# A change to a kernel

A Trainium2 kernel in Tile for eight cores. Each change is traced through the code before it is run; then its result is given, and at the end why.

## The inputs

From the reference program:

~~~python
kernel_name = 'mk_adj_ffn_d1_adj_r2_58df77'
~~~

The reference program's inputs, by name, type and shape, before any split over the cores:

~~~text
x: bfloat16 [3327, 256]
adj: bfloat16 [3327, 3327]
L0_gnn_W: bfloat16 [4, 64, 64]
L0_gnn_V: bfloat16 [4, 2, 64, 1]
L0_gnn_enc_bn_gamma: bfloat16 [256]
L0_gnn_enc_bn_beta: bfloat16 [256]
L0_gnn_enc_mlp_W: bfloat16 [256, 256]
L0_gnn_enc_mlp_b: bfloat16 [256]
L0_gnn_enc_mlp_bn_gamma: bfloat16 [256]
L0_gnn_enc_mlp_bn_beta: bfloat16 [256]
L0_gnn_dec_mlp_W: bfloat16 [256, 256]
L0_gnn_dec_mlp_b: bfloat16 [256]
L0_gnn_dec_mlp_bn_gamma: bfloat16 [256]
L0_gnn_dec_mlp_bn_beta: bfloat16 [256]
L0_ffn_Wg: bfloat16 [256, 8]
L0_ffn_bg: bfloat16 [8]
L0_ffn_W1: bfloat16 [8, 256, 1024]
L0_ffn_b1: bfloat16 [8, 1024]
L0_ffn_W2: bfloat16 [8, 1024, 256]
L0_ffn_b2: bfloat16 [8, 256]
~~~

## The kernel

This version passes the check below.

~~~python
import concourse.bass as bass
import concourse.tile as tile
from concourse import mybir
dt = mybir.dt
ALU = mybir.AluOpType
AF = mybir.ActivationFunctionType
BF, F32 = dt.bfloat16, dt.float32
N, F, H = 3327, 256, 4
NT = 26
L = 416
E = 8
FF = 1024
GROUPS = [list(range(8))]
ITS = [(0, 128), (128, 128), (256, 128), (384, 32)]
def input_shard_spec():
    return {}
def kernel(tc, ins, outs):
    nc = tc.nc
    V, S, G, T = nc.vector, nc.scalar, nc.gpsimd, nc.tensor
    out = outs[0]
    pid = nc.partition_id()
    i0 = pid * 384
    c0 = nc.s_assert_within(3072 + 32 * pid - (pid // 4), 3072, 3295,
                            skip_runtime_bounds_check_because="pid is in range(8)")
    x, adj = ins["x"], ins["adj"]
    from contextlib import ExitStack
    es = ExitStack()
    with es:
        es.enter_context(nc.allow_low_precision(reason="bf16 intermediates"))
        cst = es.enter_context(tc.sbuf_pool(name="cst", bufs=1))
        sm = es.enter_context(tc.sbuf_pool(name="sm", bufs=1))
        big = es.enter_context(tc.sbuf_pool(name="big", bufs=1))
        W1 = big.tile([128, E, 2, FF], BF, name="W1")
        Pg = tc.tile_pool(name="Pp", bufs=1, side="right")
        Pp = Pg.__enter__()
        P = Pp.tile([128, NT, H, L], BF, name="P")
        W2a = big.tile([128, 4, 8, F], BF, name="W2a")
        XA = [big.tile([128, NT, 128], BF, name=f"XA{c}") for c in range(2)]
        p0 = tc.sbuf_pool(name="p0", bufs=1)
        p0p = p0.__enter__()
        p00 = tc.sbuf_pool(name="p00", bufs=1)
        p00p = p00.__enter__()
        xl = cst.tile([128, 4, F], BF, name="xl")
        nc.sync.dma_start(out=xl[:, 0:3, :], in_=x[bass.ds(i0, 384), :].rearrange("(k p) f -> p k f", p=128))
        nc.sync.dma_start(out=xl[0:32, 3, :], in_=x[bass.ds(c0, 32), :])
        def load_adj(a, b):
            nc.sync.dma_start_transpose(out=P[:, a:b, 0, 0:384], in_=adj[bass.ds(i0, 384), a * 128:b * 128])
            nc.sync.dma_start_transpose(out=P[:, a:b, 0, 384:416], in_=adj[bass.ds(c0, 32), a * 128:b * 128])
        Wn = p0p.tile([128, 2, 64], BF, name="Wn")
        nc.scalar.dma_start(out=Wn[:], in_=ins["L0_gnn_W"].rearrange("(c r) d e -> (r d) c e", r=2))
        Vr = p00p.tile([128, 2, 2, 64], BF, name="Vr")
        Vv = ins["L0_gnn_V"].rearrange("(c r) w e o -> r c w (e o)", r=2)
        for r in range(2):
            nc.scalar.dma_start(out=Vr[64 * r:64 * r + 64], in_=Vv[r].unsqueeze(0).to_broadcast([64, 2, 2, 64]))
        names = ["enc_bn_gamma", "enc_bn_beta", "enc_mlp_b", "enc_mlp_bn_gamma", "enc_mlp_bn_beta",
                 "dec_mlp_b", "dec_mlp_bn_gamma", "dec_mlp_bn_beta"]
        rows = p0p.tile([128, 128], BF, name="rows")
        We = p0p.tile([128, 2, F], BF, name="We")
        Wd = p0p.tile([128, 2, F], BF, name="Wd")
        Wg = cst.tile([128, 2, E], BF, name="Wg")
        bgb = cst.tile([128, E], BF, name="bgb")
        b2 = cst.tile([E, F], BF, name="b2")
        ident = cst.tile([128, 128], BF, name="ident")
        inv256 = p0p.tile([128, 128], BF, name="inv256")
        Wf = p00p.tile([128, 2, 8], F32, name="Wf")
        Wbd = p0p.tile([128, 2, 128], BF, name="Wbd")
        zero = p0p.tile([128, 128], BF, name="zero")
        i256 = cst.tile([128, 1], BF, name="i256")
        mhalf = cst.tile([128, 32], F32, name="mhalf")
        ones1 = cst.tile([128, 1], BF, name="ones1")
        flags = cst.tile([128, 8], F32, name="flags")
        cnt = cst.tile([128, 1], F32, name="cnt")
        stl = sm.tile([128, 4, 6], F32, name="stl")
        mvl = sm.tile([128, 4, 2], F32, name="mvl")
        warm = sm.tile([128, 4], F32, name="warm")
        warmb = cst.tile([128, L], BF, name="warmb")
        V.memset(warmb[:], 0.0)
        def rsqrt(dst, src_var, eps):
            V.tensor_scalar(dst, src_var, eps, None, ALU.add)
            G.tensor_tensor(dst, dst, mhalf[:, 0:dst.shape[1]], op=ALU.pow)
        with tc.psum_pool(name="acc", bufs=1) as accp:
            acc = [accp.tile([128, 512], F32, name=f"acc{c}") for c in range(2)]
            sums = accp.tile([128, 4, H], F32, name="sums")
            ps = tc.psum_pool(name="ps", bufs=2)
            psp = ps.__enter__()
            order = tc.manual_schedule(engines={nc.tensor.engine, nc.vector.engine, nc.scalar.engine})
            order.__enter__()
            G.memset(ident[:], 0.0)
            G.affine_select(out=ident[:], in_=ident[:], compare_op=ALU.not_equal, fill=1.0,
                            base=0, pattern=[[-1, 128]], channel_multiplier=1)
            G.memset(Wbd[:], 0.0)
            V.memset(Wf[:], 0.0)
            V.memset(inv256[:], 1.0 / 256)
            V.memset(mvl[:], 1.0)
            V.memset(zero[:], 0.0)
            G.memset(i256[:], 1.0 / 256)
            G.memset(mhalf[:], -0.5)
            G.memset(ones1[:], 1.0)
            V.memset(flags[:], 1.0)
            V.memset(flags[:, 4:5], 0.0)
            V.memset(rows[:], 0.0)
            V.memset(warm[:], 0.0)
            for c in range(2):
                for r in range(2):
                    q = slice(64 * r, 64 * r + 64)
                    G.tensor_copy(Wbd[q, c, r * 64:r * 64 + 64], Wn[q, c, :])
            prod = p00p.tile([128, 2, 2, 64], F32, name="prod")
            wvf = p00p.tile([128, 2, 2], F32, name="wvf")
            for w in range(2):
                V.tensor_tensor(prod[:, :, w, :], Wn[:], Vr[:, :, w, :], op=ALU.mult)
            V.reduce_sum(wvf[:], prod[:], axis=mybir.AxisListType.X)
            for r in range(2):
                for c in range(2):
                    q = slice(64 * r, 64 * r + 64)
                    V.tensor_copy(Wf[q, c, 2 * c + r:8:4], wvf[q, c, :])
            Wfb = p00p.tile([128, 2, 8], BF, name="Wfb")
            V.tensor_copy(Wfb[:], Wf[:])
            xlT = cst.tile([128, 2, L], BF, name="xlT")
            tpl = [psp.tile([128, 512], BF, name=f"tpl{c}", tag="a") for c in range(2)]
            for c in range(2):
                for k, (l0, n) in enumerate(ITS):
                    T.transpose(tpl[c][:, l0:l0 + n], xl[:n, k, c * 128:(c + 1) * 128], ident[:n, :n])
                S.copy(xlT[:, c, :], tpl[c][:, 0:L])
            mwf = psp.tile([128, 8], F32, name="mwf", tag="b")
            for c in range(2):
                T.matmul(mwf[:], lhsT=inv256[:], rhs=Wfb[:, c, :], start=(c == 0), stop=(c == 1))
            for k, (l0, n) in enumerate(ITS):
                V.bn_stats(stl[:n, k, :], xl[:n, k, :])
            for k, (l0, n) in enumerate(ITS):
                V.bn_aggr(mvl[:n, k, :], stl[:n, k, :])
            rsl = sm.tile([128, 4], F32, name="rsl")
            tml = sm.tile([128, 4], F32, name="tml")
            V.tensor_scalar(tml[:], mvl[:, :, 1], 1e-5, None, ALU.add)
            S.sqrt(tml[:], tml[:])
            S.activation(warm[:], warm[:], AF.Tanh)
            Wfc = p00p.tile([128, 2, 2, 8], BF, name="Wfc")
            V.tensor_tensor(Wf[:], Wf[:], mwf[:].unsqueeze(1).to_broadcast([128, 2, 8]), op=ALU.subtract)
            V.tensor_copy(Wfc[:, 0], Wf[:])
            V.tensor_tensor(Wfc[:, 1], Wf[:], Wfc[:, 0], op=ALU.subtract)
            V.reciprocal(rsl[:], tml[:])
            fps = psp.tile([128, 4, 8], F32, name="fps", tag="b")
            for k, (l0, n) in enumerate(ITS):
                for i in range(4):
                    T.matmul(fps[:n, k, :], lhsT=xlT[:, i // 2, l0:l0 + n], rhs=Wfc[:, i % 2, i // 2, :],
                             start=(i == 0), stop=(i == 3))
            mw = psp.tile([128, F], F32, name="mw", tag="b")
            for c in range(2):
                T.matmul(mw[:, c * 128:c * 128 + 128], lhsT=inv256[:], rhs=Wbd[:, c, :], start=True, stop=True)
            fl = sm.tile([128, 2, 4, H], F32, name="fl")
            f1h = sm.tile([128, 4, H], BF, name="f1h")
            kn = ((slice(0, 3), 128), (slice(3, 4), 32))
            for kk, n in kn:
                V.tensor_tensor(fl[:n, 1, kk, :], fps[:n, kk, 4:8],
                                rsl[:n, kk].unsqueeze(2).to_broadcast([n, kk.stop - kk.start, H]), op=ALU.mult)
            F2 = sm.tile([128, NT, H], F32, name="F2")
            F2c = sm.tile([32, 8, H], F32, name="F2c")
            with tc.collective(replica_groups=GROUPS, shared_outs=[F2[:, 0:24, :], F2c[:]], sems=1) as cc:
                (r1,) = cc.sems
                i1 = cc.remote_dma_broadcast_einops(F2[:, 0:24, :], fl[:, 1, 0:3, :], remote_sem=r1, repeat="R p k f -> S p (R k) f")
                i1 += cc.remote_dma_broadcast_einops(F2c[:], fl[0:32, 1, 3, :], remote_sem=r1, repeat="R p f -> S p R f")
                cc.wait_inc(r1, i1, acquire=[F2[:, 0:24, :], F2c[:]])
            for kk, n in kn:
                V.tensor_tensor(f1h[:n, kk, :], fps[:n, kk, 0:4],
                                rsl[:n, kk].unsqueeze(2).to_broadcast([n, kk.stop - kk.start, H]), op=ALU.mult)
            F1b = p0p.tile([128, H, L], BF, name="F1b")
            for h in range(H):
                f1p = psp.tile([128, L], F32, name="f1p", tag="a")
                for k, (l0, n) in enumerate(ITS):
                    T.matmul(f1p[:, l0:l0 + n], lhsT=f1h[:n, k, h:h + 1].to_broadcast([n, 128]), rhs=ident[:n, :n],
                             start=True, stop=True)
                (S.copy if h % 2 else V.tensor_copy)(F1b[:, h, :], f1p[:])
            load_adj(0, 4)
            load_adj(4, 10)
            load_adj(10, 25)
            nc.sync.dma_start_transpose(out=P[:, 25:26, 0, 0:384], in_=adj[bass.ds(i0, 384), 3199:3327])
            nc.sync.dma_start_transpose(out=P[:, 25:26, 0, 384:416], in_=adj[bass.ds(c0, 32), 3199:3327])
            mws = p0p.tile([128, F], F32, name="mws")
            Wcf = p0p.tile([128, 2, F], F32, name="Wcf")
            Wcen = p0p.tile([128, 2, 2, F], BF, name="Wcen")
            S.copy(mws[:], mw[:])
            for c in range(2):
                o = slice(128 - c * 128, 256 - c * 128)
                q = slice(c * 128, c * 128 + 128)
                S.mul(Wcf[:, c, o], mws[:, o], -1.0)
                G.tensor_tensor(Wcf[:, c, q], Wbd[:, c, :], mws[:, q], op=ALU.subtract)
            XwL = p0p.tile([128, 2, 4, 128], BF, name="XwL")
            def emit_xw(k):
                l0, n = ITS[k]
                xw = psp.tile([128, F], F32, name="xw", tag="b")
                for i in range(4):
                    T.matmul(xw[:n, :], lhsT=xlT[:, i // 2, l0:l0 + n], rhs=Wcen[:, i % 2, i // 2, :],
                             start=(i == 0), stop=(i == 3))
                V.tensor_scalar(XwL[:n, :, k, :], xw[:n, :].rearrange("p (c f) -> p c f", c=2), rsl[:n, k:k + 1], None, ALU.mult)
            p00.__exit__(None, None, None)
            up = tc.sbuf_pool(name="up", bufs=3)
            upp = up.__enter__()
            Us = {}
            def emit_u(t):
                U = Us[t] = upp.tile([128, H, L], BF, name="U")
                for h in range(H):
                    V.tensor_scalar(U[:, h, :], F1b[:, h, :], F2[:, t, h:h + 1], None, ALU.add)
                S.activation(U[:], U[:], AF.Tanh, scale=0.5)
            def emit_exp(t):
                S.activation(Us[t][:], Us[t][:], AF.Exp, scale=0.5)
            def emit_mask(t):
                U = Us.pop(t)
                if t == 25:
                    G.memset(P[0:1, 25, 0, :], 0.0)
                V.tensor_tensor(P[:, t, 1:4], U[:, 1:4], P[:, t, 0:1, :].to_broadcast([128, 3, L]), op=ALU.mult)
                V.tensor_tensor(P[:, t, 0], U[:, 0], P[:, t, 0, :], op=ALU.mult)
            def emit_pe(t):
                for h in range(H):
                    c, r = h // 2, (h % 2) * 64
                    T.matmul(acc[c][r:r + 64, 0:L], lhsT=XA[c][:, t, r:r + 64], rhs=P[:, t, h, :],
                             start=(t == 0), stop=(t == NT - 1))
                for k, (l0, n) in enumerate(ITS):
                    for h in range(H):
                        T.matmul(sums[:n, k, h:h + 1], lhsT=P[:, t, h, l0:l0 + n], rhs=ones1[:],
                                 start=False, stop=(t == NT - 1), skip_group_check=True)
            for c in range(2):
                S.copy(Wcen[:, 0, c], Wcf[:, c, :])
            emit_u(0)
            for c in range(2):
                V.tensor_tensor(Wcen[:, 1, c], Wcf[:, c, :], Wcen[:, 0, c], op=ALU.subtract)
            emit_xw(0)
            emit_xw(1)
            emit_u(1)
            emit_exp(0)
            emit_xw(2)
            emit_xw(3)
            emit_u(2)
            emit_exp(1)
            XwC = [p0p.tile([32, 8, 128], BF, name=f"XwC{c}") for c in range(2)]
            with tc.collective(replica_groups=GROUPS, shared_outs=[XA[c][:, 0:24, :] for c in range(2)] +
                               [XwC[c][:] for c in range(2)], sems=1) as cc:
                (r2,) = cc.sems
                i2 = 0
                for c in range(2):
                    i2 += cc.remote_dma_broadcast_einops(XA[c][:, 0:24, :], XwL[:, c, 0:3, :], remote_sem=r2, repeat="R p k f -> S p (R k) f")
                    i2 += cc.remote_dma_broadcast_einops(XwC[c][:], XwL[0:32, c, 3, :], remote_sem=r2, repeat="R p f -> S p R f")
                cc.wait_inc(r2, i2, acquire=[XA[c][:, 0:24, :] for c in range(2)] + [XwC[c][:] for c in range(2)])
            for R in range(8):
                q = 32 * (R % 4)
                G.tensor_copy(F2[q:q + 32, 24 + R // 4, :], F2c[:, R, :])
                for c in range(2):
                    G.tensor_copy(XA[c][q:q + 32, 24 + R // 4, :], XwC[c][:, R, :])
            for i, n in enumerate(names):
                nc.sync.dma_start(out=rows[2 * i:2 * i + 2, :], in_=ins["L0_gnn_" + n][:].rearrange("(a b) -> a b", b=128))
            nc.sync.dma_start(out=rows[64:128, :], in_=ins["L0_ffn_b1"][:, :].rearrange("e (a b) -> (e a) b", b=128))
            nc.sync.dma_start(out=We[:], in_=ins["L0_gnn_enc_mlp_W"][:, :].rearrange("(a p) f -> p a f", p=128))
            nc.sync.dma_start(out=Wd[:], in_=ins["L0_gnn_dec_mlp_W"][:, :].rearrange("(a p) f -> p a f", p=128))
            nc.sync.dma_start(out=Wg[:], in_=ins["L0_ffn_Wg"][:, :].rearrange("(a p) f -> p a f", p=128))
            nc.sync.dma_start(out=bgb[:], in_=ins["L0_ffn_bg"][:].unsqueeze(0).to_broadcast([128, E]))
            nc.sync.dma_start(out=b2[:], in_=ins["L0_ffn_b2"][:, :])
            prm = cst.tile([128, 128], F32, name="prm")
            nb = cst.tile([128, 4], F32, name="nb")
            WbdT = cst.tile([128, 2, 128], BF, name="WbdT")
            WeT = cst.tile([128, 2, F], BF, name="WeT")
            WdT = cst.tile([128, 2, F], BF, name="WdT")
            Wgb = sm.tile([128, 2, E], F32, name="Wgb")
            Wgc = cst.tile([128, 2, 2, E], BF, name="Wgc")
            zs = sm.tile([128, 2], F32, name="zs")
            benc = sm.tile([128, 2], F32, name="benc")
            cen = sm.tile([128, 2], F32, name="cen")
            by0 = sm.tile([128, 2], F32, name="by0")
            eps5 = cst.tile([128, 1], F32, name="eps5")
            eps6 = cst.tile([128, 1], F32, name="eps6")
            G.memset(eps5[:], 1e-5)
            G.memset(eps6[:], 1e-6)
            def par(n, c):
                i = 2 * names.index(n) + c
                return prm[:, i:i + 1]
            def par2(n):
                i = 2 * names.index(n)
                return prm[:, i:i + 2]
            def prep0():
                V.tensor_copy(cnt[:], flags[:, bass.ds(pid, 1)])
                tp2 = psp.tile([128, 128], BF, name="tp2", tag="a")
                T.transpose(tp2[:], rows[:], ident[:])
                V.tensor_copy(prm[:], tp2[:])
                V.tensor_scalar(nb[:, 2:4], par2("dec_mlp_b"), -1.0, None, ALU.mult)
            def prep1():
                tp = psp.tile([128, 256], BF, name="tp", tag="a")
                for c in range(2):
                    T.transpose(tp[:, c * 128:(c + 1) * 128], Wbd[:, c, :], ident[:])
                V.tensor_copy(WbdT[:].rearrange("p a b -> p (a b)"), tp[:, 0:256])
            def prep2(src, dst):
                tp3 = psp.tile([128, 2, F], BF, name="tp3", tag="a")
                for a in range(2):
                    for c in range(2):
                        T.transpose(tp3[:, c, a * 128:(a + 1) * 128], src[:, a, c * 128:(c + 1) * 128], ident[:])
                V.tensor_copy(dst[:], tp3[:])
            def prep3():
                be1b = sm.tile([128, 2], BF, name="be1b")
                V.tensor_copy(be1b[:], par2("enc_bn_beta"))
                zb = psp.tile([128, 2], F32, name="zb", tag="a")
                for m in range(2):
                    for c in range(2):
                        T.matmul(zb[:, m:m + 1], lhsT=WeT[:, c, m * 128:(m + 1) * 128], rhs=be1b[:, c:c + 1],
                                 start=(c == 0), stop=(c == 1))
                V.tensor_tensor(benc[:], zb[:], par2("enc_mlp_b"), op=ALU.add)
                V.tensor_scalar(nb[:, 0:2], benc[:], -1.0, None, ALU.mult)
                V.tensor_scalar(cen[:], nb[:, 0:2], 0.0, None, ALU.max)
                V.tensor_scalar(zs[:], benc[:], 0.0, None, ALU.min)
                S.activation(zs[:], zs[:], AF.Exp)
            def prep4():
                V.tensor_tensor(cen[:], cen[:], zs[:], op=ALU.add)
                be2b = sm.tile([128, 2], BF, name="be2b")
                V.tensor_copy(be2b[:], par2("enc_mlp_bn_beta"))
                by = psp.tile([128, 2], F32, name="by", tag="a")
                for c in range(2):
                    T.matmul(by[:, c:c + 1], lhsT=WbdT[:, c, :], rhs=be2b[:, c:c + 1], start=True, stop=True)
                V.tensor_copy(by0[:], by[:])
            def prep5():
                mg = psp.tile([128, E], F32, name="mg", tag="a")
                for c in range(2):
                    T.matmul(mg[:], lhsT=inv256[:], rhs=Wg[:, c, :], start=(c == 0), stop=(c == 1))
                V.tensor_tensor(Wgb[:], Wg[:], mg[:].unsqueeze(1).to_broadcast([128, 2, E]), op=ALU.subtract)
                V.tensor_copy(Wgc[:, 0], Wgb[:])
                V.tensor_tensor(Wgc[:, 1], Wgb[:], Wgc[:, 0], op=ALU.subtract)
            preps = {12: prep0, 13: prep1, 14: lambda: prep2(We, WeT), 15: lambda: prep2(Wd, WdT), 16: prep3, 18: prep4, 19: prep5}
            T.matmul(sums[:].rearrange("p a b -> p (a b)"), lhsT=zero[:], rhs=zero[:, 0:16], start=True, stop=False,
                     skip_group_check=True)
            for t in range(NT):
                if 8 <= t < 24:
                    e = (t - 8) // 2
                    if t % 2 == 0:
                        G.tensor_copy(W1[0:1, e, 0, 0:1], P[0:1, t - 1, 0, 0:1])
                        nc.sync.dma_start(out=W1[:, e], in_=ins["L0_ffn_W1"][e].rearrange("(c p) f -> p c f", p=128))
                    elif e < 4:
                        G.tensor_copy(W2a[0:1, e, 0, 0:1], P[0:1, t - 1, 0, 0:1])
                        nc.sync.dma_start(out=W2a[:, e], in_=ins["L0_ffn_W2"][e].rearrange("(m p) f -> p m f", p=128))
                emit_mask(t)
                if t + 3 < NT:
                    emit_u(t + 3)
                if t + 2 < NT:
                    emit_exp(t + 2)
                if t in preps:
                    preps[t]()
                emit_pe(t)
            order.__exit__(None, None, None)
            up.__exit__(None, None, None)
            rec = sm.tile([128, 4, H], F32, name="rec")
            V.memset(rec[:], 1.0)
            V.tensor_scalar(rec[:, 0:3, :], sums[:, 0:3, :], 1e-30, None, ALU.max)
            V.tensor_scalar(rec[0:32, 3, :], sums[0:32, 3, :], 1e-30, None, ALU.max)
            V.reciprocal(rec[:], rec[:])
            rech = sm.tile([128, 2, 4, H], BF, name="rech")
            V.tensor_copy(rech[:, 0], rec[:])
            V.tensor_tensor(rech[:, 1], rec[:], rech[:, 0], op=ALU.subtract)
            Rb = cst.tile([128, 2, L], F32, name="Rb")
            XaT = cst.tile([128, 2, L], F32, name="XaT", tag="hf", bufs=1)
            for c in range(2):
                rbp = psp.tile([128, L], F32, name="rbp", tag="b")
                for k, (l0, n) in enumerate(ITS):
                    for r in range(2):
                        for w in range(2):
                            T.matmul(rbp[64 * r:64 * r + 64, l0:l0 + n],
                                     lhsT=rech[:n, w, k, 2 * c + r:2 * c + r + 1].to_broadcast([n, 64]),
                                     rhs=ident[:n, :n], start=(w == 0), stop=(w == 1))
                S.copy(Rb[:, c, :], rbp[:])
                V.tensor_tensor(XaT[:, c, :], acc[c][:, 0:L], Rb[:, c, :], op=ALU.mult)
            ps.__exit__(None, None, None)
        p0.__exit__(None, None, None)
        late = es.enter_context(tc.sbuf_pool(name="late", bufs=1))
        ps2 = es.enter_context(tc.psum_pool(name="ps2", bufs=1))
        order = tc.manual_schedule(engines={nc.tensor.engine, nc.vector.engine, nc.scalar.engine})
        order.__enter__()
        def keep_warm(n, tag):
            junk = ps2.tile([128, 512], F32, name="junk", tag=tag)
            for _ in range(n):
                T.matmul(junk[:, 0:L], lhsT=ident[:], rhs=warmb[:], start=True, stop=True)
        def load_table(func):
            S.activation(warm[:], warm[:], func)
        def bn_local(st, src, c):
            V.bn_stats(st[:, c, 0:6], src[:, 0:384])
            V.bn_stats(st[:, c, 6:12], src[:, 385:416])
            V.tensor_copy(st[:, c, 13:14], src[:, 384:385])
        def bn_tile(tagn):
            st = sm.tile([128, 2, 15], F32, name="st" + tagn)
            V.memset(st[:, :, 12:15], 0.0)
            for c in range(2):
                V.tensor_copy(st[:, c, 12:13], cnt[:])
            return st
        def bn_exchange(st, tagn):
            al = sm.tile([128, 2, 8, 15], F32, name="al" + tagn)
            with tc.collective(replica_groups=GROUPS, shared_outs=[al[:]], sems=1) as cc:
                (recv,) = cc.sems
                inc = cc.remote_dma_broadcast_einops(al[:], st[:], remote_sem=recv, repeat="R p c f -> S p c R f")
                cc.wait_inc(recv, inc, acquire=[al[:]])
            return al
        def bn_coeffs(al, gname, tagn, on_act):
            mvv = sm.tile([128, 2, 2], F32, name="mvv" + tagn)
            for c in range(2):
                V.bn_aggr(mvv[:, c, :], al[:, c].rearrange("p r f -> p (r f)"))
            sc = sm.tile([128, 2], F32, name="sc" + tagn)
            if on_act:
                S.activation(sc[:], mvv[:, :, 1], AF.Sqrt, bias=eps6[:])
                V.reciprocal(sc[:], sc[:])
            else:
                rsqrt(sc[:], mvv[:, :, 1], 1e-6)
            V.tensor_tensor(sc[:], sc[:], par2(gname), op=ALU.mult)
            return sc, mvv[:, :, 0]
        def bn_mean(sc, mv, tagn):
            sm_ = sm.tile([128, 2], F32, name="smn" + tagn)
            V.tensor_tensor(sm_[:], sc[:], mv, op=ALU.mult)
            return sm_
        def matvec(WT, xb, mps, c):
            for m in range(2):
                for mp in mps[m]:
                    T.matmul(mp[:], lhsT=WT[:, c, m * 128:(m + 1) * 128], rhs=xb[:, c, :], start=(c == 0), stop=(c == 1))
        def two_banks(tag, bufs):
            return [ps2.tile([128, L], F32, name="zz", tag=tag, bufs=bufs) for _ in range(2)]
        def exps(z, bias):
            ex = late.tile([128, L], F32, name="ex", tag="ex", bufs=2)
            S.activation(ex[:], z, AF.Exp, bias=bias)
            return ex
        st1 = bn_tile("1")
        st2_ = bn_tile("2")
        st3 = bn_tile("3")
        load_table(AF.Sqrt)
        for c in range(2):
            bn_local(st1, XaT[:, c, :], c)
        keep_warm(13, "gacc1")
        al1 = bn_exchange(st1, "1")
        sc1, mv1 = bn_coeffs(al1, "enc_bn_gamma", "1", True)
        load_table(AF.Exp)
        ncp = sm.tile([128, 2], F32, name="ncp")
        Xn = late.tile([128, 2, L], BF, name="Xn", tag="xb", bufs=2)
        Xr = late.tile([128, 2, L], F32, name="Xr", tag="xr", bufs=1)
        zz = [two_banks("mp", 4) for m in range(2)]
        for c in range(2):
            V.tensor_scalar(Xn[:, c, :], XaT[:, c, :], mv1[:, c:c + 1], sc1[:, c:c + 1], ALU.subtract, ALU.mult)
            matvec(WeT, Xn, zz, c)
        sm1 = bn_mean(sc1, mv1, "1")
        V.scalar_tensor_tensor(ncp[:], cen[:], -1.0, sm1[:], ALU.mult, ALU.subtract)
        for c in range(2):
            V.tensor_scalar(Xr[:, c, :], XaT[:, c, :], sc1[:, c:c + 1], ncp[:, c:c + 1], ALU.mult, ALU.add)
        keep_warm(4, "gacc1")
        exx = [exps(zz[m][0][:], benc[:, m:m + 1]) for m in range(2)]
        h2b = late.tile([128, 2, L], BF, name="h2b")
        hN = late.tile([128, 2, 4, 128], BF, name="hN")
        for c in range(2):
            rr = late.tile([128, L], F32, name="rr", tag="rr", bufs=2)
            V.scalar_tensor_tensor(rr[:], zz[c][1][:], nb[:, c:c + 1], Xr[:, c, :], ALU.max, ALU.add)
            V.scalar_tensor_tensor(h2b[:, c, :], exx[c][:], 1.0, rr[:], ALU.min, ALU.add)
            tn = ps2.tile([128, 4, 128], BF, name="tn", tag="tn", bufs=2)
            for k, (l0, n) in enumerate(ITS):
                T.transpose(tn[:n, k, :], h2b[:, c, l0:l0 + n], ident[:])
            if c == 0:
                S.copy(hN[:, c, 0, :], tn[:, 0, :])
                S.copy(hN[:, c, 1:3, :], tn[:, 1:3, :])
            else:
                S.copy(hN[:, c, 0:3, :], tn[:, 0:3, :])
            S.copy(hN[0:32, c, 3, :], tn[0:32, 3, :])
            if c == 0:
                keep_warm(2, "gacc1")
        keep_warm(3, "gacc1")
        hC = [late.tile([32, 8, 128], BF, name=f"hC{c}") for c in range(2)]
        XAv = [XA[c][:, 0:24, :].rearrange("p (r k) f -> p r k f", k=3) for c in range(2)]
        with tc.collective(replica_groups=GROUPS, shared_outs=[XA[c][:, 0:24, :] for c in range(2)] + [hC[c][:] for c in range(2)], sems=3) as cc:
            s0, s1, s2 = cc.sems
            i0_ = cc.remote_dma_broadcast_einops(XAv[0][:, :, 0, :], hN[:, 0, 0, :], remote_sem=s0, repeat="R p f -> S p R f")
            i1_ = cc.remote_dma_broadcast_einops(XAv[0][:, :, 1:3, :], hN[:, 0, 1:3, :], remote_sem=s1, repeat="R p k f -> S p R k f")
            i1_ += cc.remote_dma_broadcast_einops(hC[0][:], hN[0:32, 0, 3, :], remote_sem=s1, repeat="R p f -> S p R f")
            i2_ = cc.remote_dma_broadcast_einops(XA[1][:, 0:24, :], hN[:, 1, 0:3, :], remote_sem=s2, repeat="R p k f -> S p (R k) f")
            i2_ += cc.remote_dma_broadcast_einops(hC[1][:], hN[0:32, 1, 3, :], remote_sem=s2, repeat="R p f -> S p R f")
            cc.wait_inc(s0, i0_, acquire=[XAv[0][:, :, 0, :]])
            cc.wait_inc(s1, i1_, acquire=[XAv[0][:, :, 1:3, :], hC[0][:]])
            cc.wait_inc(s2, i2_, acquire=[XA[1][:, 0:24, :], hC[1][:]])
        for c in range(2):
            bn_local(st2_, h2b[:, c, :], c)
        al2 = bn_exchange(st2_, "2")
        gacc = [ps2.tile([128, 512], F32, name=f"gacc{c}", tag=f"gacc{c}") for c in range(2)]
        for c in range(2):
            for R in range(8):
                q = 32 * (R % 4)
                V.tensor_copy(XA[c][q:q + 32, 24 + R // 4, :], hC[c][:, R, :])
        def attend(c, ts, first, last):
            for t in ts:
                for r in (0, 64):
                    T.matmul(gacc[c][r:r + 64, 0:L], lhsT=XA[c][:, t, r:r + 64], rhs=P[:, t, 2 * c + r // 64, :],
                             start=(first and t == ts[0]), stop=(last and t == ts[-1]))
        attend(0, list(range(0, 24, 3)), True, False)
        attend(0, list(range(1, 24, 3)) + list(range(2, 24, 3)) + [24, 25], False, True)
        sc2, mv2 = bn_coeffs(al2, "enc_mlp_bn_gamma", "2", False)
        sm2 = bn_mean(sc2, mv2, "2")
        sm2b = sm.tile([128, 2, 2], BF, name="sm2b")
        V.tensor_copy(sm2b[:, :, 0], sm2[:])
        V.tensor_tensor(sm2b[:, :, 1], sm2[:], sm2b[:, :, 0], op=ALU.subtract)
        byp = ps2.tile([128, 2], F32, name="byp", tag="tn", bufs=2)
        byc = sm.tile([128, 3, 2], F32, name="bycs")
        Gn = late.tile([128, 2, L], BF, name="Gn", tag="xb", bufs=2)
        Yr = late.tile([128, 2, L], F32, name="Yr", tag="xr", bufs=1)
        Yc = late.tile([128, 2, L], BF, name="Yc", tag="xb", bufs=2)
        yps = {}
        def norm(c):
            V.scalar_tensor_tensor(Gn[:, c, :], gacc[c][:, 0:L], sc2[:, c:c + 1], Rb[:, c, :], ALU.mult, ALU.mult)
        def heads(c):
            yps[c] = two_banks("tn", 2)
            for yp in yps[c]:
                T.matmul(yp[:], lhsT=WbdT[:, c, :], rhs=Gn[:, c, :], start=True, stop=True)
        def head_elu(c):
            ex = exps(yps[c][1][:], byc[:, 0, c:c + 1])
            rr = late.tile([128, L], F32, name="rr", tag="rr", bufs=2)
            V.tensor_scalar(rr[:], yps[c][0][:], byc[:, 1, c:c + 1], byc[:, 2, c:c + 1], ALU.max, ALU.add)
            V.scalar_tensor_tensor(Yc[:, c, :], ex[:], 1.0, rr[:], ALU.min, ALU.add)
            V.scalar_tensor_tensor(Yr[:, c, :], ex[:], 1.0, rr[:], ALU.min, ALU.add)
        norm(0)
        attend(1, list(range(0, 13)), True, False)
        for c in range(2):
            for w in range(2):
                T.matmul(byp[:, c:c + 1], lhsT=WbdT[:, c, :], rhs=sm2b[:, c, w:w + 1], start=(w == 0), stop=(w == 1))
        V.tensor_tensor(byc[:, 0, :], by0[:], byp[:], op=ALU.subtract)
        V.tensor_scalar(byc[:, 1, :], byc[:, 0, :], -1.0, None, ALU.mult)
        V.tensor_scalar(byc[:, 2, :], byc[:, 0, :], -1.0, None, ALU.add)
        heads(0)
        head_elu(0)
        attend(1, list(range(13, 23)), False, False)
        zz = [two_banks("mp", 4) for m in range(2)]
        matvec(WdT, Yc, zz, 0)
        attend(1, list(range(23, 26)), False, True)
        norm(1)
        keep_warm(3, "gacc0")
        heads(1)
        keep_warm(6, "gacc0")
        head_elu(1)
        matvec(WdT, Yc, zz, 1)
        keep_warm(34, "gacc0")
        exx = [exps(zz[m][0][:], par("dec_mlp_b", m)) for m in range(2)]
        load_table(AF.Sqrt)
        h3 = cst.tile([128, 2, L], F32, name="h3", tag="hf", bufs=1)
        rrs = [late.tile([128, L], F32, name="rr", tag="rr", bufs=2) for c in range(2)]
        for c in range(2):
            V.scalar_tensor_tensor(rrs[c][:], zz[c][1][:], nb[:, 2 + c:3 + c], Yr[:, c, :], ALU.max, ALU.add)
        for c in range(2):
            V.scalar_tensor_tensor(h3[:, c, :], exx[c][:], 1.0, rrs[c][:], ALU.min, ALU.add)
        for c in range(2):
            bn_local(st3, h3[:, c, :], c)
        al3 = bn_exchange(st3, "3")
        sc3, mv3 = bn_coeffs(al3, "dec_mlp_bn_gamma", "3", True)
        sm3 = bn_mean(sc3, mv3, "3")
        sh3 = sm.tile([128, 2], F32, name="sh3")
        V.tensor_tensor(sh3[:], par2("dec_mlp_bn_beta"), sm3[:], op=ALU.subtract)
        Pg.__exit__(None, None, None)
        ff = es.enter_context(tc.tile_pool(name="ff", bufs=1, side="right"))
        TG = ((0, 256, (0, 1)), (256, 160, (2, 3)))
        x2 = ff.tile([128, 2, L], F32, name="x2")
        x2h = ff.tile([128, 2, L], BF, name="x2h")
        x2l = ff.tile([128, 2, L], BF, name="x2l")
        sq = ff.tile([128, 2, L], BF, name="sq")
        xfT = ff.tile([128, 2, L], BF, name="xfT")
        cT = ff.tile([E, L], BF, name="cT")
        cb = ff.tile([128, E, L], BF, name="cb")
        W2b = ff.tile([128, 4, 8, F], BF, name="W2b")
        def prepare(g):
            t0, tn_, ks = TG[g]
            sl = slice(t0, t0 + tn_)
            parts = ((slice(0, 2), 128),) if g == 0 else ((slice(0, 1), 128), (slice(1, 2), 32))
            loc = [(j, ITS[k][0], ITS[k][1]) for j, k in enumerate(ks)]
            for c in range(2):
                V.scalar_tensor_tensor(x2[:, c, sl], h3[:, c, sl], sc3[:, c:c + 1], xlT[:, c, sl], ALU.mult, ALU.add)
                S.activation(sq[:, c, sl], x2[:, c, sl], AF.Square, bias=sh3[:, c:c + 1])
                V.tensor_scalar(x2h[:, c, sl], x2[:, c, sl], sh3[:, c:c + 1], None, ALU.add)
            yield
            mq = ps2.tile([128, 2, 2], F32, name="mq", tag="tn", bufs=2)
            if g:
                V.memset(mq[:], 1.0)
            for i, src in enumerate((x2h, sq)):
                for j, l0, n in loc:
                    for c in range(2):
                        T.matmul(mq[:n, i, j:j + 1], lhsT=src[:, c, l0:l0 + n], rhs=i256[:], start=(c == 0), stop=(c == 1))
            for c in range(2):
                V.scalar_tensor_tensor(x2l[:, c, sl], x2[:, c, sl], sh3[:, c:c + 1], x2h[:, c, sl], ALU.add, ALU.subtract)
            mean = sm.tile([128, 2], F32, name=f"mean{g}")
            var = sm.tile([128, 2], F32, name=f"var{g}")
            rm = sm.tile([128, 2, 2], F32, name=f"rm{g}")
            V.tensor_copy(mean[:], mq[:, 0, :])
            V.tensor_tensor(var[:], mean[:], mean[:], op=ALU.mult)
            V.tensor_tensor(var[:], mq[:, 1, :], var[:], op=ALU.subtract)
            if g == 0:
                S.activation(rm[:, 0, :], var[:], AF.Sqrt, bias=eps5[:])
                load_table(AF.Exp)
            else:
                rsqrt(rm[:, 0, :], var[:], 1e-5)
            lgp = ps2.tile([128, 2, E], F32, name="lgp", tag="tn", bufs=2)
            for j, l0, n in loc:
                for c in range(2):
                    for i, (a, w) in enumerate(((x2h, 0), (x2h, 1), (x2l, 0))):
                        T.matmul(lgp[:n, j, :], lhsT=a[:, c, l0:l0 + n], rhs=Wgc[:, w, c, :],
                                 start=(c == 0 and i == 0), stop=(c == 1 and i == 2))
            yield
            if g == 0:
                V.reciprocal(rm[:, 0, :], rm[:, 0, :])
            rmh = sm.tile([128, 2, 2, 2], BF, name=f"rmh{g}")
            V.tensor_copy(rmh[:, 0, 0], rm[:, 0])
            V.tensor_tensor(rm[:, 1, :], rm[:, 0, :], mean[:], op=ALU.mult)
            V.tensor_tensor(rmh[:, 1, 0], rm[:, 0], rmh[:, 0, 0], op=ALU.subtract)
            V.tensor_copy(rmh[:, 0, 1], rm[:, 1])
            lg = sm.tile([128, 2, E], F32, name=f"lg{g}")
            top = sm.tile([128, 2, E], F32, name=f"top{g}")
            comb = sm.tile([128, 2, E], F32, name=f"comb{g}")
            msk = sm.tile([128, 2, E], F32, name=f"msk{g}")
            if g:
                V.memset(lg[:], 0.0)
            for kk, n in parts:
                nk = kk.stop - kk.start
                V.tensor_tensor(lg[:n, kk, :], lgp[:n, kk, :], rm[:n, 0, kk].unsqueeze(2).to_broadcast([n, nk, E]), op=ALU.mult)
            V.tensor_tensor(rmh[:, 1, 1], rm[:, 1], rmh[:, 0, 1], op=ALU.subtract)
            for kk, n in parts:
                nk = kk.stop - kk.start
                V.tensor_tensor(lg[:n, kk, :], lg[:n, kk, :], bgb[:n, :].unsqueeze(1).to_broadcast([n, nk, E]), op=ALU.add)
            yield
            rmp = [ps2.tile([128, 256], F32, name=f"rmp{i}", tag=("mp", "tn")[g], bufs=(4, 2)[g]) for i in range(2)]
            for i in range(2):
                for j, l0, n in loc:
                    for w in range(2):
                        T.matmul(rmp[i][:, l0 - t0:l0 - t0 + n], lhsT=rmh[:n, w, i, j:j + 1].to_broadcast([n, 128]), rhs=ident[:n, :n],
                                 start=(w == 0), stop=(w == 1))
            xts = []
            for c in range(2):
                xt = ff.tile([128, 256], F32, name="xt", bufs=2)
                V.scalar_tensor_tensor(xt[:, :tn_], x2[:, c, sl], sh3[:, c:c + 1], rmp[0][:, :tn_], ALU.add, ALU.mult)
                V.max(out=top[:, c, :], in_=lg[:, c, :])
                xts.append(xt)
            V.tensor_tensor(comb[:], lg[:], top[:, :, 0:1].to_broadcast([128, 2, E]), op=ALU.subtract)
            S.activation(comb[:], comb[:], AF.Exp)
            for c in range(2):
                V.tensor_tensor(xfT[:, c, sl], xts[c][:, :tn_], rmp[1][:, :tn_], op=ALU.subtract)
            V.tensor_tensor(msk[:], lg[:], top[:, :, 1:2].to_broadcast([128, 2, E]), op=ALU.is_ge)
            V.tensor_tensor(comb[:], comb[:], msk[:], op=ALU.mult)
            den = sm.tile([128, 2], F32, name=f"den{g}")
            V.reduce_sum(den[:], comb[:], axis=mybir.AxisListType.X)
            V.reciprocal(den[:], den[:])
            combb = sm.tile([128, 2, E], BF, name=f"combb{g}")
            V.tensor_tensor(combb[:], comb[:], den[:].unsqueeze(2).to_broadcast([128, 2, E]), op=ALU.mult)
            yield
            for e in range(E):
                cbp = ps2.tile([128, 256], F32, name="cbp", tag="tn", bufs=2)
                for j, l0, n in loc:
                    T.matmul(cbp[:, l0 - t0:l0 - t0 + n], lhsT=combb[:n, j, e:e + 1].to_broadcast([n, 128]), rhs=ident[:n, :n],
                             start=True, stop=True)
                S.copy(cb[:, e, t0:t0 + tn_], cbp[:, :tn_])
                yield
            tn = ps2.tile([E, 256], BF, name="tn3", tag="tn", bufs=2)
            for j, l0, n in loc:
                T.transpose(tn[:, l0 - t0:l0 - t0 + n], combb[:n, j, :], ident[:n, :n])
            S.copy(cT[:, t0:t0 + tn_], tn[:, :tn_])
            yield
        gA, gB = prepare(0), prepare(1)
        for step in range(4):
            next(gA)
            if step >= 2:
                keep_warm((5, 7)[step - 2], "gacc0")
        for e in range(4):
            G.tensor_copy(W2b[0:1, e, 0, 0:1], x2h[0:1, 1, 0:1])
            nc.sync.dma_start(out=W2b[:, e], in_=ins["L0_ffn_W2"][4 + e].rearrange("(m p) f -> p m f", p=128))
        ob = ff.tile([128, 4, F], BF, name="ob")
        oA = ff.tile([128, 16, F], BF, name="oA")
        oB = ff.tile([128, 8, F], BF, name="oB")
        oC = ff.tile([32, 8, F], BF, name="oC")
        ys = []
        def emit_out(g):
            t0, tn_, ks = TG[g]
            y = ys[g]
            oT = ff.tile([128, 2, 256], BF, name="oT", bufs=2)
            for c in range(2):
                V.scalar_tensor_tensor(oT[:, c, :tn_], x2[:, c, t0:t0 + tn_], sh3[:, c:c + 1], y[:, c, :tn_], ALU.add, ALU.add)
            for j, k in enumerate(ks):
                l0, n = ITS[k]
                tnp = ps2.tile([128, F], BF, name="tno", tag="tn", bufs=2)
                for c in range(2):
                    T.transpose(tnp[:n, c * 128:(c + 1) * 128], oT[:, c, l0 - t0:l0 - t0 + n], ident[:])
                (S.copy if j else V.tensor_copy)(ob[:n, k, :], tnp[:n, :])
            if g == 0:
                with tc.collective(replica_groups=GROUPS, shared_outs=[oA[:]], sems=1) as cc:
                    inc1 = cc.remote_dma_broadcast_einops(oA[:], ob[:, 0:2, :], remote_sem=cc.sems[0], repeat="R p k f -> S p (R k) f")
                    cc.wait_inc(cc.sems[0], inc1, acquire=[oA[:]])
                nc.sync.dma_start(out=out[0:3072, :].rearrange("(r k p) f -> k p r f", k=3, p=128)[0], in_=oA[:, 0:16:2, :])
                nc.sync.dma_start(out=out[0:3072, :].rearrange("(r k p) f -> k p r f", k=3, p=128)[1], in_=oA[:, 1:16:2, :])
            else:
                with tc.collective(replica_groups=GROUPS, shared_outs=[oB[:], oC[:]], sems=1) as cc:
                    inc1 = cc.remote_dma_broadcast_einops(oB[:], ob[:, 2, :], remote_sem=cc.sems[0], repeat="R p f -> S p R f")
                    inc1 += cc.remote_dma_broadcast_einops(oC[:], ob[0:32, 3, :], remote_sem=cc.sems[0], repeat="R p f -> S p R f")
                    cc.wait_inc(cc.sems[0], inc1, acquire=[oB[:], oC[:]])
                nc.sync.dma_start(out=out[0:3072, :].rearrange("(r k p) f -> k p r f", k=3, p=128)[2], in_=oB[:])
                nc.scalar.dma_start(out=out[3072:3200, :].rearrange("(r p) f -> p r f", p=32), in_=oC[:, 0:4, :])
                nc.scalar.dma_start(out=out[3200:3231, :], in_=oC[1:32, 4, :])
                nc.scalar.dma_start(out=out[3231:3327, :].rearrange("(r p) f -> p r f", p=32), in_=oC[:, 5:8, :])
        for g, (t0, tn_, ks) in enumerate(TG):
            y = ps2.tile([128, 2, 256], F32, name=f"y{g}", tag=f"gacc{g}")
            ys.append(y)
            pend, raw = [], []
            def down(item, last):
                e, m, hT = item
                for c in range(2):
                    T.matmul(y[:, c, :tn_], lhsT=(W2a if e < 4 else W2b)[:, e % 4, m, c * 128:(c + 1) * 128], rhs=hT[:, :tn_],
                             start=(e == 0 and m == 0 and c == 0), stop=last, skip_group_check=True)
            for i in range(64):
                e, m = i // 8, i % 8
                up_ = ps2.tile([128, 256], F32, name="up_", tag="mp", bufs=4)
                for c in range(2):
                    T.matmul(up_[:, :tn_], lhsT=W1[:, e, c, m * 128:(m + 1) * 128], rhs=xfT[:, c, t0:t0 + tn_], start=(c == 0), stop=(c == 1))
                b1c = prm[:, 64 + i:65 + i]
                hr = ff.tile([128, 256], BF, name="hr", bufs=6)
                if i % 4 == 3 and (g or i >= 32):
                    V.tensor_scalar(hr[:, :tn_], up_[:, :tn_], b1c, 0.0, ALU.add, ALU.max)
                else:
                    S.activation(hr[:, :tn_], up_[:, :tn_], AF.Relu, bias=b1c)
                raw.append((e, m, hr))
                if g == 0 and (i in (2, 3) or (i % 4 == 1 and i > 4)):
                    next(gA, None)
                while raw and (g or i > 1):
                    e_, m_, h_ = raw.pop(0)
                    hT = ff.tile([128, 256], BF, name="hT", bufs=8)
                    V.tensor_tensor(hT[:, :tn_], h_[:, :tn_], cb[:, e_, t0:t0 + tn_], op=ALU.mult)
                    pend.append((e_, m_, hT))
                if len(pend) > 5:
                    down(pend.pop(0), False)
                if g == 0 and i >= 12 and i % 4 == 0:
                    next(gB, None)
                if g == 1 and i == 8:
                    emit_out(0)
                if i == 60:
                    for c in range(2):
                        T.matmul(y[:, c, :tn_], lhsT=b2[:, c * 128:(c + 1) * 128], rhs=cT[:, t0:t0 + tn_], start=False, stop=False,
                                 skip_group_check=True)
            while pend:
                it = pend.pop(0)
                down(it, not pend)
        emit_out(1)
        order.__exit__(None, None, None)
~~~

## The check

Each version is built for the chip and then run in the instruction-level simulator with its race detector on. The run must end, and the outputs must be finite and agree with the reference within bounds. A version can fail by a data race, a semaphore race, a deadlock, NaN or inf, wrong values, a read of memory that it has not written, or a refusal by the build. The simulator fills memory that was never written with NaN and refuses most reads of bytes that still belong to an earlier tile. Tile gives a tile its slot at its first write; tiles of one tag take their slots in the order in which the code first writes them, while other ready work may be reordered; a deadlock over slots is found when the kernel is built.

## Change 1, to the kernel above

~~~diff
--- before.py
+++ after.py
@@ -560,6 +560,8 @@
             loc = [(j, ITS[k][0], ITS[k][1]) for j, k in enumerate(ks)]
             for c in range(2):
                 V.scalar_tensor_tensor(x2[:, c, sl], h3[:, c, sl], sc3[:, c:c + 1], xlT[:, c, sl], ALU.mult, ALU.add)
+            yield
+            for c in range(2):
                 S.activation(sq[:, c, sl], x2[:, c, sl], AF.Square, bias=sh3[:, c:c + 1])
                 V.tensor_scalar(x2h[:, c, sl], x2[:, c, sl], sh3[:, c:c + 1], None, ALU.add)
             yield
@@ -570,6 +572,7 @@
                 for j, l0, n in loc:
                     for c in range(2):
                         T.matmul(mq[:n, i, j:j + 1], lhsT=src[:, c, l0:l0 + n], rhs=i256[:], start=(c == 0), stop=(c == 1))
+            yield
             for c in range(2):
                 V.scalar_tensor_tensor(x2l[:, c, sl], x2[:, c, sl], sh3[:, c:c + 1], x2h[:, c, sl], ALU.add, ALU.subtract)
             mean = sm.tile([128, 2], F32, name=f"mean{g}")
@@ -583,6 +586,7 @@
                 load_table(AF.Exp)
             else:
                 rsqrt(rm[:, 0, :], var[:], 1e-5)
+            yield
             lgp = ps2.tile([128, 2, E], F32, name="lgp", tag="tn", bufs=2)
             for j, l0, n in loc:
                 for c in range(2):
@@ -611,12 +615,14 @@
                 nk = kk.stop - kk.start
                 V.tensor_tensor(lg[:n, kk, :], lg[:n, kk, :], bgb[:n, :].unsqueeze(1).to_broadcast([n, nk, E]), op=ALU.add)
             yield
-            rmp = [ps2.tile([128, 256], F32, name=f"rmp{i}", tag=("mp", "tn")[g], bufs=(4, 2)[g]) for i in range(2)]
+            rmt = ps2.tile([128, 2, 256], F32, name="rmt", tag=("mp", "tn")[g], bufs=(4, 2)[g])
+            rmp = [rmt[:, i, :] for i in range(2)]
             for i in range(2):
                 for j, l0, n in loc:
                     for w in range(2):
                         T.matmul(rmp[i][:, l0 - t0:l0 - t0 + n], lhsT=rmh[:n, w, i, j:j + 1].to_broadcast([n, 128]), rhs=ident[:n, :n],
                                  start=(w == 0), stop=(w == 1))
+            yield
             xts = []
             for c in range(2):
                 xt = ff.tile([128, 256], F32, name="xt", bufs=2)
@@ -625,6 +631,7 @@
                 xts.append(xt)
             V.tensor_tensor(comb[:], lg[:], top[:, :, 0:1].to_broadcast([128, 2, E]), op=ALU.subtract)
             S.activation(comb[:], comb[:], AF.Exp)
+            yield
             for c in range(2):
                 V.tensor_tensor(xfT[:, c, sl], xts[c][:, :tn_], rmp[1][:, :tn_], op=ALU.subtract)
             V.tensor_tensor(msk[:], lg[:], top[:, :, 1:2].to_broadcast([128, 2, E]), op=ALU.is_ge)
@@ -647,11 +654,11 @@
                 T.transpose(tn[:, l0 - t0:l0 - t0 + n], combb[:n, j, :], ident[:n, :n])
             S.copy(cT[:, t0:t0 + tn_], tn[:, :tn_])
             yield
-        gA, gB = prepare(0), prepare(1)
-        for step in range(4):
+        gA, gB, gO = prepare(0), prepare(1), None
+        for step in range(9):
             next(gA)
-            if step >= 2:
-                keep_warm((5, 7)[step - 2], "gacc0")
+            if step in (5, 7):
+                keep_warm(6, "gacc0")
         for e in range(4):
             G.tensor_copy(W2b[0:1, e, 0, 0:1], x2h[0:1, 1, 0:1])
             nc.sync.dma_start(out=W2b[:, e], in_=ins["L0_ffn_W2"][4 + e].rearrange("(m p) f -> p m f", p=128))
@@ -660,18 +667,27 @@
         oB = ff.tile([128, 8, F], BF, name="oB")
         oC = ff.tile([32, 8, F], BF, name="oC")
         ys = []
+        pend, raw = [], []
+        def down(item):
+            g, e, m, hT = item
+            tn_ = TG[g][1]
+            for c in range(2):
+                T.matmul(ys[g][:, c, :tn_], lhsT=(W2a if e < 4 else W2b)[:, e % 4, m, c * 128:(c + 1) * 128], rhs=hT[:, :tn_],
+                         start=(e == 0 and m == 0 and c == 0), stop=(e == 7 and m == 7), skip_group_check=True)
         def emit_out(g):
             t0, tn_, ks = TG[g]
             y = ys[g]
             oT = ff.tile([128, 2, 256], BF, name="oT", bufs=2)
             for c in range(2):
                 V.scalar_tensor_tensor(oT[:, c, :tn_], x2[:, c, t0:t0 + tn_], sh3[:, c:c + 1], y[:, c, :tn_], ALU.add, ALU.add)
+                yield
             for j, k in enumerate(ks):
                 l0, n = ITS[k]
                 tnp = ps2.tile([128, F], BF, name="tno", tag="tn", bufs=2)
                 for c in range(2):
                     T.transpose(tnp[:n, c * 128:(c + 1) * 128], oT[:, c, l0 - t0:l0 - t0 + n], ident[:])
                 (S.copy if j else V.tensor_copy)(ob[:n, k, :], tnp[:n, :])
+                yield
             if g == 0:
                 with tc.collective(replica_groups=GROUPS, shared_outs=[oA[:]], sems=1) as cc:
                     inc1 = cc.remote_dma_broadcast_einops(oA[:], ob[:, 0:2, :], remote_sem=cc.sems[0], repeat="R p k f -> S p (R k) f")
@@ -690,12 +706,7 @@
         for g, (t0, tn_, ks) in enumerate(TG):
             y = ps2.tile([128, 2, 256], F32, name=f"y{g}", tag=f"gacc{g}")
             ys.append(y)
-            pend, raw = [], []
-            def down(item, last):
-                e, m, hT = item
-                for c in range(2):
-                    T.matmul(y[:, c, :tn_], lhsT=(W2a if e < 4 else W2b)[:, e % 4, m, c * 128:(c + 1) * 128], rhs=hT[:, :tn_],
-                             start=(e == 0 and m == 0 and c == 0), stop=last, skip_group_check=True)
+            gO = emit_out(0)
             for i in range(64):
                 e, m = i // 8, i % 8
                 up_ = ps2.tile([128, 256], F32, name="up_", tag="mp", bufs=4)
@@ -714,19 +725,19 @@
                     e_, m_, h_ = raw.pop(0)
                     hT = ff.tile([128, 256], BF, name="hT", bufs=8)
                     V.tensor_tensor(hT[:, :tn_], h_[:, :tn_], cb[:, e_, t0:t0 + tn_], op=ALU.mult)
-                    pend.append((e_, m_, hT))
+                    pend.append((g, e_, m_, hT))
                 if len(pend) > 5:
-                    down(pend.pop(0), False)
-                if g == 0 and i >= 12 and i % 4 == 0:
+                    down(pend.pop(0))
+                if g == 0 and i >= 8 and i % 3 == 0:
                     next(gB, None)
-                if g == 1 and i == 8:
-                    emit_out(0)
+                if g == 1 and i >= 8 and i % 3 == 2:
+                    next(gO, None)
                 if i == 60:
                     for c in range(2):
                         T.matmul(y[:, c, :tn_], lhsT=b2[:, c * 128:(c + 1) * 128], rhs=cT[:, t0:t0 + tn_], start=False, stop=False,
                                  skip_group_check=True)
-            while pend:
-                it = pend.pop(0)
-                down(it, not pend)
-        emit_out(1)
+        while pend:
+            down(pend.pop(0))
+        for _ in emit_out(1):
+            pass
         order.__exit__(None, None, None)
~~~

### Trace

**Step 1. Hunks in order.**
- `prepare`: a `yield` between the `x2` write and the `sq`/`x2h` writes.
- `prepare`: a `yield` after the `mq` matmuls, so `mq` (tag `tn`, 2 slots) lives across a yield.
- `prepare`: a `yield` after the square root or `rsqrt`, before `lgp` (tag `tn`).
- `prepare`: two `rmp` tiles become halves of one tile `rmt` [128, 2, 256] F32 (tag `mp` for g=0, `tn` for g=1), with a `yield` after its matmuls.
- `prepare`: a `yield` after the `Exp` of `comb`.
- Driver: nine calls of `next(gA)` instead of four; `keep_warm(6, "gacc0")` at steps 5 and 7.
- `pend`, `raw` and `down` move out of the `g` loop; items carry `g`; `stop` comes from `e` and `m`.
- `emit_out` becomes a generator.
- The loop starts `gO`, advances `gB` at `i % 3 == 0` from 8, advances `gO` at `i % 3 == 2` from 8, and drains after both groups.

**Step 2. Does `gA` stop at the right place?** The yields of `prepare` are now: 1 after `x2`, 2 after `x2h`, 3 after `mq`, 4 after the root, 5 after `lgp`, 6 after `lg`, 7 after `rmt`, 8 after `Exp`, 9 after `combb`, 10 to 17 after each `cb`, 18 after `cT`. `for step in range(9)` ends after `combb`, where the old four steps ended. In the loop, `i in (2, 3) or (i % 4 == 1 and i > 4)` gives `cb` 0 at 2, `cb` 1 at 3, `cb` 2 at 5, `cb` 3 at 9, up to `cb` 7 at 25 and `cT` at 29. The first `hT` is made at i=2, after `cb` 0. Expert 1 starts at i=8 and expert 7 at i=56, both later than their `cb`. The `b2` matmul at i=60 follows `cT`.

**Step 3. Does `gB` finish inside g=0?** The calls fall at i = 9, 12, 15, ..., 63, which is (63−9)/3+1 = 19, and 18 are needed. `x2` comes at 9, `x2h` at 12, `mq` at 15, root at 18, `lgp` at 21, `lg` at 24, `rmt` at 27, `Exp` at 30, `xfT` and `combb` at 33, `cb` 0 at 36, `cb` 7 at 57, `cT` at 60. Call 19 takes the default `None`. Group 1 therefore finds `xfT`, `cb` and `cT` columns 256 to 415 written.

**Step 4. Can the two `tn` slots be exhausted while `gA` and `gB` interleave?** In one iteration `gA` precedes `gB`. First writes of tag `tn`: `cbp` at 9, `cbp` at 13, `mq` at 15, `cbp` at 17, `cbp` at 21, `lgp` at 21, `cbp` at 25, `rmt` at 27, `tn3` at 29, `cbp` at 36 and on.
- `mq` is held to 18, where V does `mean` and `var`. Only `cbp` at 17 comes between, taking the other slot; its `S.copy` is in the same step.
- `cbp` at 21 takes the slot of `mq`, freed at 18. `lgp` takes that of `cbp` 17.
- `lgp` is read at 24. `cbp` 25 needs only the slot of `cbp` 21, already copied.
- `rmt` at 27 takes the slot of `lgp`. It is read at 30 (`rmp[0]`) and 33 (`rmp[1]`). `tn3` at 29 takes the slot of `cbp` 25 and is copied at once.
- `cbp` at 36 comes after the read at 33.

Never more than two are live, and every freeing instruction stands earlier in the ordered streams than the writer that needs it. There is no cycle.

**Step 5. Do two halves in one bank spoil each other?** `rmt` is 2 × 256 × 4 = 2048 bytes, exactly one bank, and each matmul writes at most 128 columns. The PSUM page of the Trainium skill states that a starting matmul clears the written-bits of the whole bank on the 32-partition quadrants it writes, but not the data, and that two groups open at once in one bank and quadrant therefore cannot both start. Here `for w in range(2)` is innermost: each column range is started and finished before the next start. The start of `rmp[1]` clears bits of `rmp[0]`, whose sum is finished and is only read afterwards. For g=1 columns 0 to 159 are written (128 + 32), and the readers take `[:, :tn_]` = 160. `rmt[:, i, :]` is an access pattern, sliced as `mv1[:, c:c + 1]` already is.

The V readers wait for matmuls that are all earlier than the read, and Tile serializes engines on one bank. Each takes one PSUM operand (`x2` or `xts[c]` is in SBUF). Values are right.

**Step 6. Tag `mp` and banks for g=0.** `rmt` takes one `mp` slot of four; the earlier `zz` tiles have been read by `exps` and `rrs`. It is read by step 9, before `up_` begins. Totals stay at `gacc0`, `gacc1`, four `mp` and two `tn`: eight banks. The junk tiles on `gacc0` come after `norm(0)` read `gacc[0]` and before the first write of `y0`.

**Step 7. Data that crosses the new yields.** `x2l` is made at yield 4 and used for `lgp` at 5. For g=1, `rsqrt` on G fills `rm[:, 0, :]` at i=18, and V reads it at 24 under Tile's tracked dependence. The memset of `mq` for g=1 stands on V before its matmuls, so its unwritten rows hold 1.0. `xt` has two slots: `gA` has consumed its pair before `gB` writes another at 30. Group 1 writes columns 256 and up, disjoint from group 0's readers. `load_table(AF.Exp)` still follows the `Sqrt` of g=0.

**Step 8. Do carried `pend` items reach the right accumulator?** In g=0, i=2 yields three items, i=5 makes six, and one `down` runs each trip from then. At the end the items of i=59 to 63 remain; `raw` is empty because its `while` drains it each trip. In g=1, i=0 to 4 issue these five with `g`=0, so `ys[0]` and `tn_`=256. At i=5 the first g=1 item (e=0, m=0, c=0) starts `y1` in tag `gacc1`, another bank; c=1 finds cleared bits and overwrites. The `b2` matmul of g=0 at i=60 is after the start at i=5 and before the stopping item; that of g=1 likewise. `t0` in the `hT` line is current, because `raw` never crosses. At most six `hT` tiles wait, under `bufs=8`.

**Step 9. Is `y0` complete when `emit_out(0)` reads it?** `gO = emit_out(0)` is made in both passes, but the first object is never advanced. In g=1 the calls are at 8 (oT c=0), 11 (c=1), 14 (k=0), 17 (k=1), and 20 (collective and DMAs, then the end). The last `down` for `y0` is at i=4, issued on TensorE before 8, and V waits for its completion through Tile's dependence. Both halves of `oT` exist before the transposes at 14. `tno` finds `tn` idle, since `gB` ended in g=0. No yield stands inside `with tc.collective`. After the loop `pend` is drained and `for _ in emit_out(1)` runs the whole second generator with `ys[1]`.

**Step 10. Collectives and space.** The wait counts and semaphores of both output collectives are unchanged; the first moves from i=8 to i=20 on every core alike. No SBUF tile is added.

**Step 11. Weighing.** No fault was met. The riskiest new access is the `tn` sharing between `mq` or `rmt` of `gB` and the `cbp` tiles, closed by the reads at 18 and 33 preceding the writers at 21 and 36. Next comes the bank shared by the halves of `rmt`, closed by the inner `w` loop. The forecast is that the version passes.

Verdict before the run: it passes the check (chance of passing: 91 in 100).

### Result

The version passed the check.

## Why change 1 passed

A near version deadlocked:

~~~text
concourse.bass_interp.DeadlockException: Deadlock detected!
Tile tn3_2145 (needed by I-2146, InstMatmult from kernel.py::653) is waiting for a slot of tag 'tn' of pool 'ps2' (bufs=2); all of that tag's slots are held by rmp0_2121, rmp1_2122.
If the tiles on a line above must be live at the same time, raise bufs= for their tag or give some of them another tag.
Core 0, ins I-2147, InstMatmult from kernel.py::653 deadlocked waiting for instruction I-2146, InstMatmult from kernel.py::653 to start in instruction I-2147
Core 0, ins I-2148, InstTensorCopy from kernel.py::654 deadlocked waiting for instruction I-2147, InstMatmult from kernel.py::653 to complete in instruction I-2148
[cut]
~~~

From that version to this one:

~~~diff
--- before.py
+++ after.py
@@ -616,5 +616,6 @@
                 V.tensor_tensor(lg[:n, kk, :], lg[:n, kk, :], bgb[:n, :].unsqueeze(1).to_broadcast([n, nk, E]), op=ALU.add)
             yield
-            rmp = [ps2.tile([128, 256], F32, name=f"rmp{i}", tag=("mp", "tn")[g], bufs=(4, 2)[g]) for i in range(2)]
+            rmt = ps2.tile([128, 2, 256], F32, name="rmt", tag=("mp", "tn")[g], bufs=(4, 2)[g])
+            rmp = [rmt[:, i, :] for i in range(2)]
             for i in range(2):
                 for j, l0, n in loc:
~~~

The tightest place is tag `tn`, `bufs=2`, once the first group's generator `gA` and the second group's `gB` interleave in the g=0 loop. For g=1, `rmt` is first written at i=27; `rmp[0]` is read at i=30 and `rmp[1]` at i=33. Between that write and those reads, at i=29, `gA` writes `tn3`.

`rmt = ps2.tile([128, 2, 256], F32, name="rmt", ...)` makes both halves one tile of 2 × 256 × 4 = 2048 bytes, one PSUM bank, so one slot stays free for `tn3`.

In the near version the halves were two tiles, and the message says all slots of `tn` "are held by rmp0_2121, rmp1_2122" while `tn3_2145` waits. The rest of the cycle is cut from the message; the likely path follows from the code. TensorE's order is fixed by `manual_schedule`, so the `up_` matmuls of i=30 stand behind the `tn3` transpose. VectorE's `hT` of i=30 needs them, and the `xt` reads that would free `rmp0` stand behind that `hT`.

Sharing a bank is sound because `for w in range(2)` is innermost: each sum is finished before the next starting matmul. By the PSUM page such a start clears the bank's written-bits, not its data. The rule of slots held until their readers run comes from the message and the code.

The trace in hindsight. Step 4 decided it: it lists `rmt` at 27, `tn3` at 29 and the reads at 30 and 33, and these recount correctly. Step 5 closes the bank sharing. Steps 2, 3, 8 and 9 recount too: 19 calls of `gB` for 18 yields, five carried items, `gO` at 8, 11, 14, 17 and 20.

Step 4's naming of which slot each tile takes is a guess; only the count of live tiles is needed. Step 11 names `mq`, `rmt` and `cbp`, but omits `tn3`, the tile on which the near version stopped.

The pass settles the slots at the build, and the carried accumulation and the split output in the simulator; a run on a chip is not run.

To carry over. When two generators that share a two-slot PSUM tag are interleaved, list the tag's first writes and last reads by trip. Check that each slot's freeing read stands earlier, on its in-order engine, than work that depends on the waiting writer.
